# A change to a kernel

A Trainium2 kernel in raw Bass. Each change is traced through the code before it is run; then its result is given, and at the end why.

## The inputs

From the reference program:

~~~python
kernel_name = 'mk_decoder_postln_d1_seqx_r4_445c36'
~~~

The reference program's inputs, by name, type and shape:

~~~text
x: float32 [4, 512, 512]
ctx_1024: float32 [4, 512, 256]
L0_attn_log_decay: float32 [16]
L0_attn_Wq: float32 [512, 512]
L0_attn_Wk: float32 [512, 512]
L0_attn_Wv: float32 [512, 512]
L0_attn_Wo: float32 [512, 512]
L0_attn_Wg1: float32 [512, 32]
L0_attn_Wg2: float32 [32, 512]
L0_attn_norm_w: float32 [512]
L0_xattn_Wq: float32 [128, 256]
L0_xattn_bq: float32 [128]
L0_xattn_Wk: float32 [128, 256]
L0_xattn_bk: float32 [128]
L0_ffn_gate_w: float32 [512, 1536]
L0_ffn_up_w: float32 [512, 1536]
L0_ffn_down_w: float32 [1536, 512]
L0_ffn_gate_scale: float32 [1536]
L0_ffn_up_scale: float32 [1536]
L0_ffn_down_scale: float32 [512]
~~~

## The kernel

This version passes the check below. Parts that the changes do not touch are left out, as marked.

~~~python
from contextlib import ExitStack
import concourse.bass as bass
from concourse import mybir
F32 = mybir.dt.float32
F32R = mybir.dt.float32r
F16 = mybir.dt.float16
BF16 = mybir.dt.bfloat16
U32 = mybir.dt.uint32
I32 = mybir.dt.int32
ALU = mybir.AluOpType
ACT = mybir.ActivationFunctionType
AX_X = mybir.AxisListType.X
P = 128
B, N, D = 4, 512, 512
H, HD = 16, 32
C = N // P
K = D // P
G = K
J = P // HD
CTX = 256
KC = CTX // P
FF = 1536
FT = FF // P
# ... lines 24 to 32 left out
def f32v(ap):
    return ap.bitcast(F32)
def build(nc, x, ctx_in, ld, wq, wk, wv, wo, wg1, wg2, nw, xwq, xbq, xwk, xbk,
# ... lines 36 to 43 left out
    with ExitStack() as top:
        def sem(name):
            return top.enter_context(nc.semaphore(name))
        def sb(name, shape, dt=F32, stack=top):
            return stack.enter_context(nc.sbuf_tensor(name, shape, dt))
        bank = [top.enter_context(nc.psum_tensor(f"bank{i}", [P, 512], F32)) for i in range(8)]
        ident = sb("ident", [P, P])
        wgu = sb("wgu", [P, 2, K, FF], F16)
# ... lines 52 to 57 left out
        with ExitStack() as ph:
            def s1(name, shape, dt=F32):
                return sb(name, shape, dt, ph)
# ... lines 61 to 64 left out
            xt_hi = s1("xt_hi", [P, K, N], F32R)
            xt_lo = s1("xt_lo", [P, K, N], F32R)
            qt_hi = s1("qt_hi", [P, N], F32R)
            qt_lo = s1("qt_lo", [P, N], F32R)
            kt_hi = s1("kt_hi", [P, N], F32R)
            kt_lo = s1("kt_lo", [P, N], F32R)
            v = s1("v", [P, C, D])
            probs = s1("probs", [P, C, J, P])
            qf = s1("qf", [P, N])
            kf = s1("kf", [P, N])
# ... lines 75 to 81 stand in the diff
            state = s1("state", [P, C - 1, HD])
            decay = s1("decay", [P, G, J, P])
            qdec = s1("qdec", [P, G, P])
            kdec_t = s1("kdec_t", [P, H])
            head_rows = s1("head_rows", [P, J])
            ramp_p = s1("ramp_p", [P, 1])
# ... lines 88 to 101 stand in the diff
            mv = s1("mv", [P, C, 2])
            var_e = s1("var_e", [P, C])
            rstd = s1("rstd", [P, C])
            ldb = s1("ldb", [P, H])
            ldp = s1("ldp", [P, G])
            nw_p = s1("nw_p", [P, K])
            wq_raw = wdn[:, 4:12, :].rearrange("p f d -> p (f d)").bitcast(F32).rearrange("p (k d) -> p k d", k=K)
# ... lines 109 to 115 stand in the diff
            diff = osq[:, 1, :]
            ramp_i = qd[:, 0, 0, :].bitcast(I32)
            ramp = qd[:, 0, 1, :]
            wv_loaded, wo_loaded = sem("wv_loaded"), sem("wo_loaded")
            FIRST, REST = slice(0, P), slice(P, D)
# ... lines 121 to 137 left out
            b5_ps, b5_done, g1h_done = sem("b5_ps"), sem("b5_done"), sem("g1h_done")
            qhi_done, q_split, khi_done, k_split = sem("qhi_done"), sem("q_split"), sem("khi_done"), sem("k_split")
            qd_ready = sem("qd_ready")
            sc_ps, probs_done, pv_done, og_done = sem("sc_ps"), sem("probs_done"), sem("pv_done"), sem("og_done")
            state_step, sq_ready, ss_ps, ss_done = sem("state_step"), sem("sq_ready"), sem("ss_ps"), sem("ss_done")
            rs_ready, rs_wide_done, bc_ps, bc_done = sem("rs_ready"), sem("rs_wide_done"), sem("bc_ps"), sem("bc_done")
            oth_done, ot_done, wo_ps, y_done = sem("oth_done"), sem("ot_done"), sem("wo_ps"), sem("y_done")
# ... lines 145 to 159 left out
            SC_BANK = (2, 3, 6, 7)
# ... lines 161 to 163 left out
            def b5_use(name, g):
                return B5_ORDER.index((name, g))
# ... lines 166 to 169 left out
            def b5_read(b, n):
                return 1 + B5_USES * b + n + 1
            def heads(b, nb):
# ... lines 173 to 213 stand in the diff
                        ("q", 0, 0), ("k", 0, 0), ("q_split", 0, 0), ("setup", 0, 4), ("k_split", 0, 0),
                        ("v", 0, 0), ("v", 0, 1), ("setup", 0, 5), ("q_decay", 0, 0), ("v", 0, 2), ("prep", 0, 0),
                        ("v", 0, 3), ("k_turned", 0, 0), ("g1", 0), ("wo", 0), ("tables", 0)]
            def last_batch():
                b, g = B - 1, G - 1
                st = heads(b, None)
                weights = st.index(("k", b, g)) + 1
# ... lines 221 to 235 stand in the diff
                    stage(*st)
                with eng.Fori(0, B - 1) as i:
                    for st in heads(i, i + 1) + outputs_and_values(i, i + 1):
                        stage(*st)
                for st in last_batch():
                    if st[0] == "X":
# ... lines 242 to 262 left out
        with ExitStack() as ph:
# ... lines 264 to 301 left out
            xp_ps, xp_done, xhi_done, exp_done = sem("xp_ps"), sem("xp_done"), sem("xhi_done"), sem("exp_done")
# ... lines 303 to 311 left out
            def share(first, end, quarter):
                return [first + (end - first) * (quarter + i) // 4 for i in range(2)]
            def sq_piece(n):
                i, f4, k = n // (3 * K), n // K % 3, n % K
                dst = (fu_hi, fu_lo)[n // FT][:, n % FT, :].bitcast(BF16)
                return dst, wgu[:, i, k, f4 * 512:(f4 + 1) * 512]
            CT, QK, AT, XM, X2T = 0, KC, KC + 10, KC + 14, KC + 18
            def en_use(m):
                return KC + 2 + 4 * (m // 2) + m % 2
            def x1t_use(t):
# ... lines 322 to 329 stand in the diff
                return XP_USES * b + n + 1
            def xp_read(b, n):
                return 2 + XP_USES * b + n + 1
            def xhi(b, n):
                return len(HIGHS) * b + HIGHS.index(n) + 1
            X_STAGES = [[], [("ctx",)], [("qk",)], [("en", 0, 1)], [("x1t", 0, 1)], [("en", 2, 3)], [("x1t", 2, 3)],
                        [("at", 0, 1)], [("at", 2, 3)], [("xm", 0)], [("xm", 1)], [("xm", 2), ("xm", 3)],
                        [("x2t", 0, 1)], [("x2t", 2, 3)], [], []]
# ... lines 338 to 364 left out
            def sync_phase2(sp):
                def first_loads():
                    sp.wait_ge(pa_ps, pa_result(B - 1, pa_use("v", C - 1)))
# ... lines 368 to 374 left out
                def later_loads():
                    sp.wait_ge(pa_ps, PA_USES * (B + 1))
# ... lines 377 to 448 left out
            def scalar_phase2(act):
# ... lines 450 to 454 left out
                def x_stage(b, st):
# ... lines 456 to 490 left out
                    elif st[0] == "x2t":
                        for t in st[1:]:
                            high(b, X2T + t, x2t_hi[:, :, t * P:(t + 1) * P], blocks(b, X2T + t), func=ACT.Copy,
                                 scale=X2_SCALE)
                def fuse_high(i, f):
                    act.wait_ge(gu_done, 2 + i * FT + f + 1)
                    nc.scalar.activation(fu_hi[:, f, :], fu[:, f % 2, :], ACT.Copy).then_inc(fhi_done, 1)
# ... lines 498 to 510 left out
            def tensor_phase2(pe):
                def column_norms():
                    pe.wait_ge(const2, 3)
                    pe.wait_ge(og_done, 1 + B * G)
                    for n in range(SQ):
# ... lines 516 to 522 left out
                        for f in range(4):
                            col = (k * 2 + i) * FT + f4 * 4 + f
                            mm = nc.tensor.matmul(bank[4][:, col:col + 1], sq_piece(n)[0][:, f * P:(f + 1) * P],
                                                  ones[:], start=True, stop=True)
                    mm.then_inc(norms_done, 1)
                def three(out_, a_hi, a_lo, b_hi, b_lo, ks):
                    for k in ks:
                        for q, (a, bb) in enumerate(((a_hi, b_hi), (a_hi, b_lo), (a_lo, b_hi))):
# ... lines 531 to 538 stand in the diff
                def x_stage(b, st):
                    if st[0] == "weights":
                        pe.wait_ge(xw_loaded, 32)
                        pe.wait_ge(qkv_done, qkv_read(B - 1, pa_use("q", G - 1)))
                        for i in range(2):
                            for k in range(KC):
                                mm = nc.tensor.transpose(bank[0][:, (i * KC + k) * P:(i * KC + k + 1) * P],
                                                         xw_raw[:, i, k * P:(k + 1) * P], ident[:])
                        mm.then_inc(xw_ps, 1)
                    elif st[0] == "norms":
                        column_norms()
                    elif st[0] == "ctx":
                        if isinstance(b, int):
                            pe.wait_ge(xw_done, 2)
                            pe.wait_ge(qkv_done, QKV_USES * B)
                        pe.wait_ge(cn_loaded, 16 * (b + 1))
                        for k in range(KC):
                            turn(b, CT + k, lambda t: cn[:, t, k * P:(k + 1) * P], range(C))
# ... lines 557 to 563 stand in the diff
                        for t in st[1:]:
                            pe.wait_ge(x1_loaded[t], 16 * (b + 1))
                            turn(b, x1t_use(t), lambda k: x1n[:, t, k * P:(k + 1) * P], range(K))
                    elif st[0] == "en":
# ... lines 568 to 574 stand in the diff
                    elif st[0] == "at":
                        for m in st[1:]:
                            pe.wait_ge(xp_done, xp_read(b, en_use(m)))
                            turn(b, AT + m, lambda k: att[:, m, k * P:(k + 1) * P], range(K))
                    elif st[0] == "xm":
# ... lines 580 to 586 stand in the diff
                    elif st[0] == "x2t":
                        for t in st[1:]:
                            pe.wait_ge(x2_ready, b * C + t + 1)
                            turn(b, X2T + t, lambda k: x2n[:, t, k * P:(k + 1) * P], range(K))
                def inner_tile(i, f):
                    if f == 0:
                        pe.wait_ge(xp_done, xp_read(i, X2T + C - 1))
                    pe.wait_ge(gu_done, i * FT + f + 1)
                    for w, (first_bank, ready) in enumerate(((0, g_ps), (2, u_ps))):
                        for k in range(K):
                            for q, xt in enumerate((x2t_hi, x2t_lo)):
                                mm = nc.tensor.matmul(bank[first_bank + f % 2][:], wgu[:, w, k, f * P:(f + 1) * P],
                                                      xt[:, k, :], start=(k + q == 0), stop=(k == K - 1 and q == 1))
                        mm.then_inc(ready, 1)
                def down_tile(i, t):
# ... lines 602 to 605 left out
                    for f in range(FT):
                        if t == 0 and f >= FT - 2:
                            pe.wait_ge(flo_done, 2 + i * FT + f + 1)
                        for q, fa in enumerate((fu_hi, fu_lo)):
                            mm = nc.tensor.matmul(bank[4 + t % 2][:], fa[:, f, t * P:(t + 1) * P], wdn[:, f, :],
                                                  start=(f + q == 0), stop=(f == FT - 1 and q == 1))
                    mm.then_inc(dn_ps, 1)
# ... lines 613 to 769 left out
        with nc.Block() as block:
# ... lines 771 to 834 left out
            def _(pool):
                def set_up(part):
# ... lines 837 to 849 left out
                    elif part == 3:
                        for k in range(K):
                            pool.wait_ge(wvo_hi_done, k + 1)
                            nc.gpsimd.tensor_tensor(w_lo["wv"][:, k, :], wv_raw[:, k, :], f32v(w_hi["wv"][:, k, :]),
                                                    ALU.subtract).then_inc(wlo_done, 1)
# ... lines 855 to 871 left out
                def stage(name, b, *a):
# ... lines 873 to 875 left out
                    if name == "wo":
                        for k in range(K):
                            pool.wait_ge(wvo_hi_done, K + k + 1)
                            nc.gpsimd.tensor_tensor(w_lo["wo"][:, k, :], wo_raw[:, k, :], f32v(w_hi["wo"][:, k, :]),
                                                    ALU.subtract).then_inc(wlo_done, 1)
                    elif name == "prep":
# ... lines 882 to 890 left out
                        nc.gpsimd.tensor_tensor(dst, piece, magic[:, r % 2, :], ALU.subtract).then_inc(prep_done, 1)
                    elif name == "q_decay":
                        g = a[0]
                        m = b * G + g
                        if g >= 2 or not isinstance(b, int):
                            pool.wait_ge(pv_done, 4 * (m - 1))
                        if isinstance(b, int) and g == 0:
                            pool.wait_ge(tables_done, 1)
                        pool.wait_ge(qkv_done, qkv_read(b, pa_use("q", g)))
                        nc.gpsimd.tensor_tensor(
                            qd[:, g % 2, :, :], qf[:, P:N].rearrange("p (c s) -> p c s", c=C - 1),
# ... lines 902 to 908 stand in the diff
                        n = b * C + c + 1
                        pool.wait_ge(mv_ready, n)
# ... lines 911 to 917 left out
            def _(act):
                def set_up(part):
# ... lines 920 to 926 left out
                    elif part == 3:
                        act.wait_ge(ramps_done, 3)
                        act.wait_ge(ldp_loaded, 16 * J)
                        nc.scalar.activation(kdec_t[:], ldb[:], ACT.Exp, scale=ramp_p[:, 0:1])
                        for g in range(G):
                            mm = nc.scalar.activation(qdec[:, g, :], ramp, ACT.Exp, scale=ldp[:, g:g + 1],
                                                      bias=ldp[:, g:g + 1])
                        mm.then_inc(tables_done, 1)
                def stage(name, b, *a):
# ... lines 936 to 951 left out
                    elif name == "x":
                        t = a[0]
                        act.wait_ge(pa_ps, pa_result(b, t))
                        nc.scalar.activation(xt_hi[:, :, t * P:(t + 1) * P],
                                             bank[x_bank(b, t)][:].rearrange("p (k c) -> p k c", k=K), ACT.Copy
                                             ).then_inc(xth_done, 1)
                    elif name in ("q", "k", "v"):
                        n = pa_use(name, a[0])
                        m = b * G + a[0]
# ... lines 961 to 968 stand in the diff
                    elif name == "q_split":
                        m = b * G + a[0]
                        act.wait_ge(qkv_done, qkv_read(b, pa_use("q", a[0])))
                        if a[0] > 0 or not isinstance(b, int):
                            act.wait_ge(sc_ps, m)
                        nc.scalar.activation(qt_hi[:], qf[:], ACT.Copy).then_inc(qhi_done, 1)
                    elif name == "k_split":
                        act.wait_ge(qkv_done, qkv_read(b, pa_use("k", a[0])))
                        nc.scalar.activation(kt_hi[:], kf[:], ACT.Copy).then_inc(khi_done, 1)
                    elif name == "g1":
                        act.wait_ge(b5_ps, b5_result(b, b5_use("g1", 0)))
                        nc.scalar.activation(g1_st[:], bank[5][:], ACT.Copy).then_inc(g1h_done, 1)
# ... lines 981 to 987 stand in the diff
                        if isinstance(b, int) and b == 0 and a[0] == 0:
                            act.wait_ge(tables_done, 1)
                        turned = bank[5][:, 0:(C - 1) * P].rearrange("p (c s) -> p c s", c=C - 1)
                        for j in range(J):
                            h = a[0] * J + j
                            r = slice(j * HD, (j + 1) * HD)
                            mm = nc.scalar.activation(kn[:, :, r], turned[:, :, r], ACT.Identity,
                                                      scale=kdec_t[:, h:h + 1])
# ... lines 996 to 1003 stand in the diff
                        n = b * G + g + 1
                        act.wait_ge(rs_ready, n)
                        act.wait_ge(bc_ps, n)
                        nc.scalar.activation(rs_wide[:].rearrange("p c (j e) -> p (c j) e", j=J),
# ... lines 1008 to 1019 stand in the diff
                pe.sem_inc(pa_ps, PA_USES)
                pe.sem_inc(wo_ps, 1)
# ... lines 1022 to 1031 stand in the diff
                        pe.wait_ge(b5_done, b5_read(b, b5_use("state", g)))
                    span = slice(c * P, (c + 1) * P)
                    for j in range(J):
                        cols = slice((g * J + j) * HD, (g * J + j + 1) * HD)
                        mm = nc.tensor.matmul(bank[4][j * HD:(j + 1) * HD, span], v[:, c, cols], probs[:, c, j, :],
                                              start=(c == 0), stop=(c == 0), skip_group_check=True)
                    if c >= 1:
                        for j in range(J):
                            r = slice(j * HD, (j + 1) * HD)
                            mm = nc.tensor.matmul(bank[4][r, span], state[r, c - 1, :], qd[r, g % 2, c - 1, :],
                                                  start=False, stop=True, skip_group_check=True)
                    mm.then_inc(pv_done, 1)
                def stage(name, b, *a):
                    first_batch = isinstance(b, int) and b == 0
                    if name == "x":
# ... lines 1047 to 1054 left out
                        for k in range(K):
                            mm = nc.tensor.transpose(bank[x_bank(b, t)][:, k * P:(k + 1) * P],
                                                     xy[:, t, k * P:(k + 1) * P], ident[:])
                        mm.then_inc(pa_ps, 1)
                    elif name in ("q", "k"):
# ... lines 1060 to 1071 left out
                        mm.then_inc(pa_ps, 1)
                    elif name == "v":
# ... lines 1074 to 1076 left out
                        for k in range(K):
                            if first_batch and t == 0:
                                pe.wait_ge(wlo_done, k + 1)
                            for i, (xt, wt) in enumerate(((xt_hi, w_hi), (xt_hi, w_lo), (xt_lo, w_hi))):
                                mm = nc.tensor.matmul(bank[n % 2][:], xt[:, k, t * P:(t + 1) * P], wt["wv"][:, k, :],
                                                      start=(k + i == 0), stop=(k == K - 1 and i == 2))
                        mm.then_inc(pa_ps, 1)
                    elif name == "g1":
                        if first_batch:
                            pe.wait_ge(wlo_done, K + 2)
                        pe.wait_ge(b5_done, b5_free(b, b5_use("g1", 0)))
                        for k in range(K):
                            for i, (wt, xt) in enumerate(((wg1_a, xt_hi), (wg1_b, xt_lo))):
                                mm = nc.tensor.matmul(bank[5][:], wt[:, k, :], xt[:, k, :],
                                                      start=(k + i == 0), stop=(k == K - 1 and i == 1))
                        mm.then_inc(b5_ps, 1)
                    elif name == "scores":
                        g = a[0]
                        m = b * G + g
                        pe.wait_ge(q_split, m + 1)
                        pe.wait_ge(k_split, m + 1)
                        pe.wait_ge(probs_done, 1 + J * m)
                        if g == 0:
                            pe.wait_ge(y_done, 1 + C * b)
                        for c in range(C):
                            ch = slice(c * P, (c + 1) * P)
                            for i, (kt, qt) in enumerate(((kt_hi, qt_hi), (kt_hi, qt_lo), (kt_lo, qt_hi))):
                                for j in range(J):
                                    r = slice(j * HD, (j + 1) * HD)
                                    mm = nc.tensor.matmul(bank[SC_BANK[j]][:, ch], kt[r, ch], qt[r, ch],
                                                          start=(i == 0), stop=(i == 2))
                        mm.then_inc(sc_ps, 1)
                    elif name == "values":
                        values(b, *a)
                    elif name == "k_turned":
                        g = a[0]
                        pe.wait_ge(qkv_done, qkv_read(b, pa_use("k", g)))
                        pe.wait_ge(b5_done, b5_free(b, b5_use("kn", g)))
                        for c in range(C - 1):
                            mm = nc.tensor.transpose(bank[5][:, c * P:(c + 1) * P], kf[:, c * P:(c + 1) * P], ident[:])
                        mm.then_inc(b5_ps, 1)
                    elif name == "state":
# ... lines 1119 to 1124 stand in the diff
                                cols = slice((g * J + j) * HD, (g * J + j + 1) * HD)
                                mm = nc.tensor.matmul(bank[5][j * HD:(j + 1) * HD, c * HD:(c + 1) * HD],
                                                      kn[:, c, j * HD:(j + 1) * HD], v[:, c, cols],
                                                      start=True, stop=True)
                        mm.then_inc(b5_ps, 1)
# ... lines 1130 to 1135 stand in the diff
                        pe.wait_ge(head_rows_step, 1 + J)
                        pe.wait_ge(wqk_lo_done, 4)
# ... lines 1138 to 1145 stand in the diff
                        mm.then_inc(ss_ps, 1)
# ... lines 1147 to 1173 stand in the diff
            @block.vector
            def _(dve):
                def in_two_parts(n, w, w_raw, part, cols):
# ... lines 1177 to 1179 left out
                    nc.vector.tensor_tensor(w_lo[w][:, :, cols], w_raw[:, :, cols], f32v(w_hi[w][:, :, cols]),
                                            ALU.subtract).then_inc(wqk_lo_done, 1)
                def set_up(part):
                    if part == 0:
                        dve.sem_inc(b5_done, 1)
                        dve.sem_inc(probs_done, 1)
# ... lines 1186 to 1191 stand in the diff
                        dve.wait_ge(head_rows_step, 1)
                        for j in range(J):
# ... lines 1194 to 1209 left out
                    elif part == 5:
# ... lines 1211 to 1219 left out
                        for k in range(K):
                            nc.vector.tensor_scalar(wo_raw[:, k, :], wo_raw[:, k, :], nw_p[:, k:k + 1],
                                                    GROUP_SCALE ** 0.5 / 2, ALU.mult, ALU.mult).then_inc(wo_scaled, 1)
                def x1(b, c):
                    dve.wait_ge(rstd_ready, b * C + c + 1)
                    nc.vector.tensor_scalar(xy[:, c, :], xy[:, c, :], mv[:, c, 0:1], rstd[:, c:c + 1],
                                            ALU.subtract, ALU.mult).then_inc(x1_ready, 1)
                def stage(name, b, *a):
# ... lines 1228 to 1240 left out
                    elif name == "x":
# ... lines 1242 to 1244 left out
                        nc.vector.tensor_tensor(xt_lo[sl], bank[x_bank(b, t)][:].rearrange("p (k c) -> p k c", k=K),
                                                f32v(xt_hi[sl]), ALU.subtract).then_inc(xt_done, 1)
                    elif name == "q_split":
                        dve.wait_ge(qhi_done, b * G + a[0] + 1)
                        nc.vector.tensor_tensor(qt_lo[:], qf[:], f32v(qt_hi[:]), ALU.subtract).then_inc(q_split, 1)
                    elif name == "k_split":
                        dve.wait_ge(khi_done, b * G + a[0] + 1)
                        nc.vector.tensor_tensor(kt_lo[:], kf[:], f32v(kt_hi[:]), ALU.subtract).then_inc(k_split, 1)
                    elif name == "g1":
                        dve.wait_ge(g1h_done, b + 1)
                        q = slice(HD, 2 * HD)
                        nc.vector.tensor_tensor(g1_st[q, :], bank[5][q, :], f32v(g1_st[q, :]), ALU.subtract
                                                ).then_inc(b5_done, 1)
# ... lines 1258 to 1261 left out
                    elif name == "probs":
                        g = a[0]
                        dve.wait_ge(sc_ps, b * G + g + 1)
                        for j in range(J):
                            nc.vector.tensor_tensor(
                                probs[:, :, j, :], bank[SC_BANK[j]][:].rearrange("p (c s) -> p c s", c=C),
                                decay[:, g, j, :].unsqueeze(1).to_broadcast([P, C, P]), ALU.mult
                                ).then_inc(probs_done, 1)
                    elif name == "state":
                        g = a[0]
                        m = b * G + g
                        dve.wait_ge(b5_ps, b5_result(b, b5_use("state", g)))
                        nc.vector.tensor_copy(state[:, 0, :], bank[5][:, 0:HD]).then_inc(state_step, 1)
                        for c in range(1, C - 1):
                            dve.wait_ge(state_step, 2 * m + c)
                            nc.vector.scalar_tensor_tensor(
                                out=state[:, c, :], in0=state[:, c - 1, :], scalar=qdec[:, g, P - 1:P],
                                in1=bank[5][:, c * HD:(c + 1) * HD], op0=ALU.mult, op1=ALU.add
                                ).then_inc((state_step, b5_done)[c // (C - 2)], 1)
                    elif name == "gated":
                        g = a[0]
                        if g == 0:
# ... lines 1284 to 1290 stand in the diff
                        g = a[0]
                        dve.wait_ge(ss_ps, b * G + g + 1)
                        nc.vector.tensor_scalar(ss_e[:, g, :], bank[4][:, 0:C * J], EPS * GROUP_SCALE, None, ALU.add
                                                ).then_inc(ss_done, 1)
# ... lines 1295 to 1307 stand in the diff
                        dve.wait_ge(wo_ps, 1 + n)
                        dve.wait_ge(y_loaded[c], 16 * (b + 1))
                        nc.vector.tensor_tensor(xy[:, c, :], bank[6 + c % 2][:], xy[:, c, :], ALU.add
# ... lines 1311 to 1324 left out
def kernel(**inputs):
# ... lines 1326 to 1331 left out
    for name in _INS:
        a = _np.ascontiguousarray(inputs[name])
        arrays[f"in_{name}_dram"] = a
        args.append(nc.dram_tensor(f"in_{name}_dram", a.shape, _mybir.dt.from_np(a.dtype), kind="ExternalInput").ap())
    args.append(nc.dram_tensor("out_0_dram", (B, N, D), _mybir.dt.float32, kind="ExternalOutput").ap())
# ... lines 1337 to 1339 left out
~~~

## The check

Each version is built for the chip and then run in the instruction-level simulator with its race detector on. The run must end, and the outputs must be finite and agree with the reference within bounds. A version can fail by a data race, a semaphore race, a deadlock, NaN or inf, wrong values, a read of memory that it has not written, or a refusal by the build. The simulator fills memory that was never written with NaN and refuses most reads of bytes that still belong to an earlier tile. The race detector takes semaphore waits and drains, with what follows from them, as order. Queue order serves between TensorE's matmuls and transposes, except in the row-tile case below; on another engine it does not order a compute instruction's write after an earlier compute instruction's read, whatever the distance. It also counts as data races, when nothing orders them, two engines on one PSUM bank and 32-partition quadrant, reads included; two matmuls from different row tiles of one tiling mode into one bank and quadrant; and two Pool instructions in which different Q7 cores both read or both write the same 16 partitions, the cores being counted from each operand's start partition. A wait on an engine's compute instruction covers its earlier compute instructions. Most reads of SBUF or PSUM bytes last written under another tensor's name are refused, padding included.

## Change 1, to the kernel above

~~~diff
--- before.py
+++ after.py
@@ -75,7 +75,7 @@
             qd = s1("qd", [P, 2, C - 1, P])
             kn = s1("kn", [P, C - 1, P])
             g1_st = s1("g1_st", [P, N], F32R)
-            gt = s1("gt", [P, C, P])
+            gt = qf[:]
             wg1_a = s1("wg1_a", [P, K, P], F32R)
             wg1_b = s1("wg1_b", [P, K, P], F32R)
             wg2_st = s1("wg2_st", [P, D], F32R)
@@ -88,14 +88,14 @@
             ramp_pi = s1("ramp_pi", [P, 1], I32)
             raw = s1("raw", [P, 2, 512])
             magic = s1("magic", [P, 2, 512])
-            rs_wide = s1("rs_wide", [P, C, P])
+            osq = s1("osq", [P, C, P])
+            rs_wide = osq
             w_hi["wo"] = s1("wo_hi", [P, K, D], F32R)
             w_lo["wo"] = s1("wo_lo", [P, K, D], F32R)
-            og = s1("og", [P, G, N])
-            ot_hi = s1("ot_hi", [P, 2, K, P], F32R)
-            ot_lo = s1("ot_lo", [P, 2, K, P], F32R)
+            og = s1("og", [P, 2, N])
+            ot_hi = s1("ot_hi", [P, G, N], F32R)
+            ot_lo = s1("ot_lo", [P, G, N], F32R)
             xy = s1("xy", [P, C, D])
-            osq = s1("osq", [P, C, P])
             ss_e = s1("ss_e", [P, G, C * J])
             rs = s1("rs", [P, G, C * J])
             bst = s1("bst", [P, 6])
@@ -109,7 +109,8 @@
             wk_raw = (wgu[:, 0, 1:4, :].rearrange("p k f -> p (k f)").bitcast(F32)[:, 0:K * D]
                       .rearrange("p (k d) -> p k d", k=K))
             wv_raw = probs[:].rearrange("p c j n -> p c (j n)")
-            wo_raw = og[:]
+            wo_raw = (wgu[:, 1, 1:4, :].rearrange("p k f -> p (k f)").bitcast(F32)[:, 0:K * D]
+                      .rearrange("p (k d) -> p k d", k=K))
             g1raw = raw[:, 0, :].rearrange("p (k m) -> p k m", k=K)
             g2raw = raw[:, 1, :]
             diff_i = osq[:, 0, :].bitcast(I32)
@@ -173,41 +174,39 @@
                 st = []
                 for g in range(G):
                     later = (b, g + 1) if g < G - 1 else (nb, 0)
-                    scores = [("scores", b, g)]
-                    if g >= 2:
-                        scores.append(("heads_back", b, g - 2))
-                    scores.append(("probs", b, g))
+                    scores = [("scores", b, g), ("probs", b, g)]
                     if g == G - 1 and nb is None:
                         return st + scores
                     q = [("q",) + later]
-                    st += q + scores if g == 0 else scores + q
-                    st.append(("q_decay",) + later)
+                    if g == 0:
+                        st += q + scores
+                    else:
+                        st += scores + [("ss", b, g - 1)] + q
+                    st += [("q_decay",) + later, ("state", b, g), ("q_split",) + later]
                     if g >= 1:
-                        st.append(("ss", b, g - 1))
-                    st += [("state", b, g), ("q_split",) + later]
+                        st.append(("wide", b, g - 1))
                     if g in (1, 3):
                         st.append(("prep", b, (2, 5)[g // 2]))
                     st.append(("k",) + later)
+                    if g >= 1:
+                        st.append(("heads_back", b, g - 1))
                     for c in range(C):
                         if g == G - 2 and nb is not None:
                             st.append(("x", nb, c))
+                        if c == C - 1:
+                            st.append(("gate", b, g))
                         st.append(("values", b, g, c))
                         if c == 0:
                             st.append(("k_split",) + later)
-                        if c == 1:
-                            st.append(("gate", b, g))
-                    st.append(("gated", b, g))
-                    st.append(("k_turned",) + later)
-                    if g >= 1:
-                        st.append(("wide", b, g - 1))
-                    st.append(("prep", b, (1, 3, 4, 6)[g]))
+                        if c == 1 and g >= 1:
+                            st.append(("ot", b, g - 1))
+                    st += [("gated", b, g), ("k_turned",) + later, ("prep", b, (1, 3, 4, 6)[g])]
                 return st
             def outputs_and_values(b, nb):
                 g = G - 1
-                return [("g1", nb), ("ss", b, g), ("v", nb, 0), ("heads_back", b, g - 1), ("prep", b, 7),
-                        ("wide", b, g), ("v", nb, 1), ("heads_back", b, g), ("ot", b, 0), ("ot", b, 1),
-                        ("v", nb, 2), ("out", b, 0), ("prep", b, 8), ("ot", b, 2), ("v", nb, 3), ("out", b, 1),
-                        ("ot", b, 3), ("out", b, 2), ("prep", nb, 0), ("out", b, 3), ("end", b)]
+                return [("v", nb, 0), ("ss", b, g), ("g1", nb), ("wide", b, g), ("v", nb, 1), ("prep", b, 7),
+                        ("v", nb, 2), ("heads_back", b, g), ("ot", b, g), ("v", nb, 3), ("out", b, 0), ("prep", b, 8),
+                        ("out", b, 1), ("out", b, 2), ("prep", nb, 0), ("out", b, 3), ("end", b)]
             def first_batch_start():
                 return [("setup", 0, 0), ("masks", 0, 0), ("masks", 0, 1), ("x", 0, 0), ("x", 0, 1), ("setup", 0, 1),
                         ("x", 0, 2), ("x", 0, 3), ("setup", 0, 2), ("masks", 0, 2), ("masks", 0, 3), ("setup", 0, 3),
@@ -221,15 +220,15 @@
                 ctx = st.index(("values", b, g - 1, 2))
                 return [("X", "first loads")] + st[:weights] + [("X", "loads"), ("X", "weights")] + st[weights:ctx] + [
                     ("X", "ctx")] + st[ctx:] + [
-                    ("X", "qk"), ("ss", b, g - 1), ("state", b, g), ("prep", b, 5), ("X", "en", 0, 1), ("gate", b, g),
-                    ("values", b, g, 0), ("values", b, g, 1), ("values", b, g, 2), ("values", b, g, 3),
-                    ("gated", b, g), ("X", "x1t", 0, 1), ("ss", b, g), ("wide", b, g - 1), ("prep", b, 6),
-                    ("X", "en", 2, 3), ("heads_back", b, g - 1), ("X", "x1t", 2, 3), ("prep", b, 7),
-                    ("wide", b, g), ("heads_back", b, g), ("X", "at", 0, 1), ("X", "at", 2, 3), ("prep", b, 8),
-                    ("ot", b, 0), ("ot", b, 1), ("out", b, 0), ("X", "squares", 0), ("X", "xm", 0),
-                    ("out", b, 1), ("ot", b, 2), ("X", "squares", 1), ("X", "xm", 1), ("ot", b, 3),
+                    ("ss", b, g - 1), ("X", "qk"), ("state", b, g), ("prep", b, 5), ("wide", b, g - 1), ("X", "en", 0, 1),
+                    ("heads_back", b, g - 1), ("values", b, g, 0), ("values", b, g, 1), ("ot", b, g - 1),
+                    ("values", b, g, 2), ("gate", b, g), ("values", b, g, 3), ("gated", b, g),
+                    ("X", "x1t", 0, 1), ("ss", b, g), ("X", "en", 2, 3), ("prep", b, 6), ("wide", b, g),
+                    ("X", "x1t", 2, 3), ("prep", b, 7), ("X", "at", 0, 1), ("heads_back", b, g), ("ot", b, g),
+                    ("X", "at", 2, 3), ("prep", b, 8),
+                    ("out", b, 0), ("X", "squares", 0), ("X", "xm", 0), ("out", b, 1), ("X", "squares", 1), ("X", "xm", 1),
                     ("X", "squares", 2), ("X", "xm", 2), ("X", "squares", 3), ("X", "xm", 3), ("out", b, 2),
-                    ("X", "x2t", 0, 1), ("out", b, 3), ("X", "norms"), ("X", "x2t", 2, 3), ("end", b),
+                    ("X", "x2t", 0, 1), ("out", b, 3), ("X", "x2t", 2, 3), ("X", "norms"), ("end", b),
                     ("X", "scales")]
             def run(eng, stage, x_stage, inner_tile, down_tile, tail=None):
                 for st in first_batch_start():
@@ -322,8 +321,13 @@
                 return KC + 4 + 4 * (t // 2) + t % 2
             HIGHS = ([CT + k for k in range(KC)] + [QK, QK + 1] + [x1t_use(t) for t in range(C)]
                      + [AT + m for m in range(C)] + [X2T + t for t in range(C)])
+            EN0 = KC + 2
+            def first_x(b):
+                return isinstance(b, int) and b == 0
             def xp(b, n):
-                return bank[(0 if isinstance(b, int) and b == 0 else 6) + n % 2]
+                if first_x(b):
+                    return bank[n % 2 if n < EN0 else n % 4]
+                return bank[6 + n % 2]
             def xp_result(b, n):
                 return XP_USES * b + n + 1
             def xp_free(b, n):
@@ -531,8 +535,15 @@
                             mm = nc.tensor.matmul(out_, a(k), bb(k), start=(k == 0 and q == 0),
                                                   stop=(k == len(ks) - 1 and q == 2))
                     return mm
+                def wait_for_bank(b, n):
+                    if not first_x(b) or n < EN0 + 2:
+                        pe.wait_ge(xp_done, xp_free(b, n))
+                    elif n < EN0 + 4:
+                        pe.wait_ge(probs_done, 1 + J * G * B)
+                    else:
+                        pe.wait_ge(xp_done, xp_read(b, n - 4))
                 def turn(b, n, src, ks):
-                    pe.wait_ge(xp_done, xp_free(b, n))
+                    wait_for_bank(b, n)
                     for k in ks:
                         mm = nc.tensor.transpose(xp(b, n)[:, k * P:(k + 1) * P], src(k), ident[:])
                     mm.then_inc(xp_ps, 1)
@@ -557,7 +568,7 @@
                     elif st[0] == "qk":
                         pe.wait_ge(xp_done, xp_read(b, CT + KC - 1))
                         for i in range(2):
-                            pe.wait_ge(xp_done, xp_free(b, QK + i))
+                            wait_for_bank(b, QK + i)
                             three(xp(b, QK + i)[:], lambda k: xw_hi[:, i, k, :], lambda k: xw_lo[:, i, k, :],
                                   lambda k: ct_hi[:, k, :], lambda k: ct_lo[:, k, :], range(KC)).then_inc(xp_ps, 1)
                     elif st[0] == "x1t":
@@ -568,7 +579,7 @@
                         if st[1] == 0:
                             pe.wait_ge(xp_done, xp_read(b, QK + 1))
                         for m in st[1:]:
-                            pe.wait_ge(xp_done, xp_free(b, en_use(m)))
+                            wait_for_bank(b, en_use(m))
                             mc = slice(m * P, (m + 1) * P)
                             three(xp(b, en_use(m))[:], lambda k: qk_hi[:, 0, mc], lambda k: qk_lo[:, 0, mc],
                                   lambda k: qk_hi[:, 1, :], lambda k: qk_lo[:, 1, :], range(1)).then_inc(xp_ps, 1)
@@ -580,7 +591,7 @@
                         t = st[1]
                         if t == 0:
                             pe.wait_ge(xp_done, xp_read(b, AT + C - 1))
-                        pe.wait_ge(xp_done, xp_free(b, XM + t))
+                        wait_for_bank(b, XM + t)
                         tc = slice(t * P, (t + 1) * P)
                         three(xp(b, XM + t)[:], lambda k: x1t_hi[:, k, tc], lambda k: x1t_lo[:, k, tc],
                               lambda k: att_hi[:, k, :], lambda k: att_lo[:, k, :], range(K)).then_inc(xp_ps, 1)
@@ -902,7 +913,7 @@
                             qdec[:, g, :].unsqueeze(1).to_broadcast([P, C - 1, P]), ALU.mult).then_inc(qd_ready, 1)
                     elif name == "ss":
                         g = a[0]
-                        pool.wait_ge(ss_done, b * G + g + 1)
+                        pool.wait_ge(ss_done, 1 + b * G + g + 1)
                         nc.gpsimd.tensor_tensor(rs[:, g, :], ss_e[:, g, :], neg_half[:], ALU.pow).then_inc(rs_ready, 1)
                     elif name == "out":
                         c = a[0]
@@ -961,8 +972,7 @@
                         dst = {"q": qf[:], "k": kf[:], "v": v[:, a[0], :]}[name]
                         act.wait_ge(pa_ps, pa_result(b, n))
                         if name == "q" and (a[0] > 0 or not isinstance(b, int)):
-                            act.wait_ge(q_split, m)
-                            act.wait_ge(qd_ready, m)
+                            act.wait_ge(og_done, 1 + m - 1)
                         if name == "k" and (a[0] > 0 or not isinstance(b, int)):
                             act.wait_ge(k_split, m)
                         nc.scalar.activation(dst, bank[n % 2][:], ACT.Silu).then_inc(qkv_done, 1)
@@ -981,7 +991,7 @@
                     elif name == "gated":
                         n = b * G + a[0] + 1
                         act.wait_ge(og_done, 1 + n)
-                        nc.scalar.activation(osq[:], og[:, a[0], :].rearrange("p (c s) -> p c s", c=C), ACT.Square
+                        nc.scalar.activation(osq[:], og[:, a[0] % 2, :].rearrange("p (c s) -> p c s", c=C), ACT.Square
                                              ).then_inc(sq_ready, 1)
                     elif name == "k_turned":
                         act.wait_ge(b5_ps, b5_result(b, b5_use("kn", a[0])))
@@ -996,8 +1006,10 @@
                         mm.then_inc(b5_done, 1)
                     elif name == "gate":
                         act.wait_ge(b5_ps, b5_result(b, b5_use("gate", a[0])))
-                        act.wait_ge(og_done, b * G + a[0] + 1)
-                        nc.scalar.activation(gt[:], bank[5][:].rearrange("p (c d) -> p c d", c=C), ACT.Tanh, scale=0.5
+                        if not isinstance(b, int) or b < B - 1 or a[0] < G - 1:
+                            act.wait_ge(q_split, b * G + a[0] + 2)
+                            act.wait_ge(qd_ready, b * G + a[0] + 2)
+                        nc.scalar.activation(gt, bank[5][:], ACT.Tanh, scale=0.5
                                              ).then_inc(b5_done, 1)
                     elif name == "wide":
                         g = a[0]
@@ -1008,12 +1020,10 @@
                                              rs[:, g, :].unsqueeze(2).to_broadcast([P, C * J, HD]), ACT.Copy
                                              ).then_inc(rs_wide_done, 1)
                     elif name == "ot":
-                        c = a[0]
-                        if c == 0:
-                            act.wait_ge(bc_done, 1 + G * (b + 1))
-                        act.wait_ge(wo_ps, 1 + b * C + max(c - 1, 0))
-                        nc.scalar.activation(ot_hi[:, c % 2, :, :], og[:, :, c * P:(c + 1) * P], ACT.Copy
-                                             ).then_inc(oth_done, 1)
+                        g = a[0]
+                        act.wait_ge(bc_done, 1 + b * G + g + 1)
+                        act.wait_ge(wo_ps, 1 + b * C)
+                        nc.scalar.activation(ot_hi[:, g, :], og[:, g % 2, :], ACT.Copy).then_inc(oth_done, 1)
                 run(act, stage, *scalar_phase2(act))
             @block.tensor
             def _(pe):
@@ -1022,10 +1032,7 @@
                 pe.sem_inc(bc_ps, 1)
                 def values(b, g, c):
                     if c == 0:
-                        if g == 0:
-                            pe.wait_ge(bc_done, 1 + b * G)
-                        else:
-                            pe.wait_ge(ss_done, b * G + g)
+                        pe.wait_ge(ss_done, 1 + b * G + g)
                         pe.wait_ge(probs_done, 1 + J * (b * G + g + 1))
                     if c == 1:
                         pe.wait_ge(qd_ready, b * G + g + 1)
@@ -1119,6 +1126,7 @@
                         g = a[0]
                         if g == 0:
                             pe.wait_ge(qkv_done, qkv_read(b, V0 + C - 1))
+                            pe.wait_ge(bc_done, 1 + b * G)
                         pe.wait_ge(b5_done, b5_free(b, b5_use("state", g)))
                         for c in range(C - 1):
                             for j in range(J):
@@ -1130,6 +1138,8 @@
                     elif name == "gate":
                         g = a[0]
                         pe.wait_ge(b5_done, b5_free(b, b5_use("gate", g)))
+                        if g >= 1:
+                            pe.wait_ge(bc_done, 1 + b * G + g)
                         nc.tensor.matmul(bank[5][:], wg2_st[:, g * P:(g + 1) * P], g1_st[:], start=True, stop=True
                                          ).then_inc(b5_ps, 1)
                     elif name == "tables":
@@ -1138,8 +1148,6 @@
                     elif name == "ss":
                         g = a[0]
                         pe.wait_ge(sq_ready, b * G + g + 1)
-                        if g in (1, 2):
-                            pe.wait_ge(bc_done, 1 + b * G + g)
                         for c in range(C):
                             mm = nc.tensor.matmul(bank[4][:, c * J:(c + 1) * J], osq[:, c, :], head_rows[:],
                                                   start=True, stop=True)
@@ -1147,27 +1155,29 @@
                     elif name == "heads_back":
                         g = a[0]
                         pe.wait_ge(rs_wide_done, b * G + g + 1)
-                        if g < 2:
-                            pe.wait_ge(og_done, 1 + b * G + g + 2)
-                        elif g == 2:
-                            pe.wait_ge(ss_done, G * (b + 1))
+                        if g < G - 1:
+                            pe.wait_ge(b5_done, b5_read(b, b5_use("state", g + 1)))
+                        elif isinstance(b, int) and b == B - 1:
+                            pe.wait_ge(b5_done, b5_read(b, b5_use("gate", g)))
                         else:
-                            pe.wait_ge(bc_done, 1 + b * G + g)
+                            pe.wait_ge(b5_done, b5_read(b + 1, b5_use("g1", 0)))
                         for c in range(C):
-                            mm = nc.tensor.transpose(bank[4][:, c * P:(c + 1) * P], rs_wide[:, c, :], ident[:])
+                            mm = nc.tensor.transpose(bank[5][:, c * P:(c + 1) * P], rs_wide[:, c, :], ident[:])
                         mm.then_inc(bc_ps, 1)
                     elif name == "out":
                         c = a[0]
                         if first_batch or not isinstance(b, int):
                             pe.wait_ge(wlo_done, 2 * K + 2)
-                        pe.wait_ge(ot_done, b * C + c + 1)
                         if c == 0:
+                            pe.wait_ge(ot_done, b * G + G - 1)
                             pe.wait_ge(probs_done, 1 + J * G * (b + 1))
                         if c >= 2:
                             pe.wait_ge(y_done, 1 + b * C + c - 1)
                         for k in range(K):
+                            if c == 0 and k == K - 1:
+                                pe.wait_ge(ot_done, b * G + G)
                             for i, (ot, wt) in enumerate(((ot_hi, w_hi), (ot_hi, w_lo), (ot_lo, w_hi))):
-                                mm = nc.tensor.matmul(bank[6 + c % 2][:], ot[:, c % 2, k, :], wt["wo"][:, k, :],
+                                mm = nc.tensor.matmul(bank[6 + c % 2][:], ot[:, k, c * P:(c + 1) * P], wt["wo"][:, k, :],
                                                       start=(k + i == 0), stop=(k == K - 1 and i == 2))
                         mm.then_inc(wo_ps, 1)
                 run(pe, stage, *tensor_phase2(pe))
@@ -1186,6 +1196,7 @@
                         dve.sem_inc(y_done, 1)
                         dve.sem_inc(og_done, 1)
                         dve.sem_inc(bc_done, 1)
+                        dve.sem_inc(ss_done, 1)
                         for t in range(C):
                             dve.sem_inc(x1_stored[t], 16)
                         nc.vector.memset(head_rows[:], 0.0).then_inc(head_rows_step, 1)
@@ -1284,7 +1295,7 @@
                             dve.wait_ge(wlo_done, 2 * K + 2)
                         dve.wait_ge(b5_done, b5_read(b, b5_use("gate", g)))
                         dve.wait_ge(pv_done, C * (b * G + g + 1))
-                        nc.vector.scalar_tensor_tensor(out=og[:, g, :], in0=gt[:].rearrange("p c s -> p (c s)"),
+                        nc.vector.scalar_tensor_tensor(out=og[:, g % 2, :], in0=gt,
                                                        scalar=1.0, in1=bank[4][:], op0=ALU.add, op1=ALU.mult
                                                        ).then_inc(og_done, 1)
                     elif name == "ss":
@@ -1295,13 +1306,13 @@
                     elif name == "heads_back":
                         g = a[0]
                         dve.wait_ge(bc_ps, 1 + b * G + g + 1)
-                        nc.vector.tensor_tensor(og[:, g, :], og[:, g, :], bank[4][:], ALU.mult
+                        nc.vector.tensor_tensor(og[:, g % 2, :], og[:, g % 2, :], bank[5][:], ALU.mult
                                                 ).then_inc(bc_done, 1)
                     elif name == "ot":
-                        c = a[0]
-                        dve.wait_ge(oth_done, b * C + c + 1)
-                        nc.vector.tensor_tensor(ot_lo[:, c % 2, :, :], og[:, :, c * P:(c + 1) * P],
-                                                f32v(ot_hi[:, c % 2, :, :]), ALU.subtract).then_inc(ot_done, 1)
+                        g = a[0]
+                        dve.wait_ge(oth_done, b * G + g + 1)
+                        nc.vector.tensor_tensor(ot_lo[:, g, :], og[:, g % 2, :], f32v(ot_hi[:, g, :]), ALU.subtract
+                                                ).then_inc(ot_done, 1)
                     elif name == "out":
                         c = a[0]
                         n = b * C + c + 1
~~~

### Trace

1. Hunks in order.
   - `gt` becomes a view of `qf`; `rs_wide` becomes `osq`.
   - `og` goes to 2 slots; `ot_hi`/`ot_lo` go to `[P, G, N]`.
   - `wo_raw` moves into `wgu[:, 1, 1:4]`.
   - `heads`, `outputs_and_values` and `last_batch` are reordered, and `ot` becomes per group.
   - `xp` of the first X batch uses banks 0-3 from use 4, with `wait_for_bank`.
   - Pool `ss` counts one more, and DVE gives `ss_done` a start of 1.
   - ACT `q` drops `q_split, m` and `qd_ready, m` for `og_done, 1 + m - 1`. `gate` gains two waits.
   - PE `values`, `state`, `gate`, `ss`, `heads_back` and `out` change waits; `heads_back` moves from bank 4 to bank 5.
   - DVE `gated`, `heads_back` and `ot` use the slot `g % 2`.

2. Space and views. `gt` -2 KiB, `rs_wide` -2, `og` -4, `ot_hi`/`ot_lo` +8: net 0. The `wo_raw` view has 3·1536 f16 = 9216 B and uses 8192 B, so it fits. In `gated`, `in0=gt` is SBUF and `in1` is PSUM, which is legal for VectorE. Do prep writes hit `wo_raw`? Pool `wo` follows `prep 0`, whose destination is left out. Later preps follow a DVE `gated` that waits `wlo_done, 2 * K + 2`, through `ss_done`, so reads of `wo_raw` are over.

3. `osq` as `rs_wide`. `wide(g)` waits `rs_ready`, which follows DVE `ss` and PE's read of `osq`. `gated(g+1)` on ACT waits DVE `gated(g+1)`, issued after DVE `heads_back(g)`, which waited `bc_ps`. PE's transposes of the wide rows are over. Closed by `dve.wait_ge(bc_ps, 1 + b * G + g + 1)`.

4. Bank 4. `ss_done` starts at 1; DVE `ss(m)` makes it m+2. `values` with `1 + b * G + g` asks for `ss(m-1)`, and m=0 passes on the start value. Pool asks for m+2. Both counts agree.

5. Bank 5. `heads_back(g)` for g<3 waits for the `state` read of g+1. The next use, `gate(g+1)`, waits `bc_done >= 1+bG+g+1`, and `heads_back(m)` makes it m+2. For g=3 it waits for next batch's `g1` read; the following `state(b+1,0)` waits `bc_done >= 1+(b+1)G`. The last batch waits for `gate(3)`. PE, ACT and DVE meet no uncovered pair. The order state, gate, kn per group is kept.

6. `og` slots. DVE `ot(g)` reads slot g%2 and DVE `gated(g+2)` writes it. Queue order does not serve here. `gated(g+2)` waits `pv_done`; PE's `values(g+2)` waited `probs_done` from DVE `probs(g+2)`, issued after `ot(g)`. Ordered. ACT's read is covered by `oth_done`. `ot_hi` reuse waits `wo_ps, 1 + b * C`, the previous batch's four outs. `out(0)` asks `ot_done` bG+3 and then bG+4 before k=3, which matches.

7. X banks. Uses 4,5 fall on banks 0,1 after uses 2,3. Uses 6,7 fall on banks 2,3, closed by `probs_done, 1 + J * G * B`. Use 8 waits for the read of 4. `inner_tile` waits for use 23. The consumers of `en` are left out, but both possible engines run `en` before `x1t`.

8. Deadlock trial, group 1. PE: scores, ss(0), q(2), state(1), k(2), heads_back(0), values 0-2, gate(1), values 3, k_turned(2). `ss(0)` needs ACT `gated(0)`, earlier on ACT. `heads_back(0)` needs DVE `state(1)`, listed earlier. ACT `gate(1)` needs `q_split >= 3` and `qd_ready >= 3`, both from group 2's stages listed earlier; Pool `q_decay(2)` needs `pv_done >= 4`. No cycle. Last batch: `gate(3)` adds no wait, and ACT `gated(2)` already waited for DVE's read of `gt`; `gate(2)` waited for all readers of q(3).

9. `qf`, steady state. `q(m)` overwrites the tanh of m-2 and needs `gated(m-2)`, which makes `og_done` m. The wait `1 + m - 1` = m fits. Is the reader of q(m-1) also done? It is if a gate written between q(m-1) and q(m) waited for it: `gate(m-2)` waits `q_split >= m` and `qd_ready >= m`. For m=5, `gate(3)` does this. For m=2, `gate(0)` does.

10. `qf`, first trip. m=1, `q(0,1)` in the loop at i=0: the wait is `og_done >= 1`, met by `dve.sem_inc(og_done, 1)`. There is no `gate(-1)`. The removed waits were `q_split >= 1` and `qd_ready >= 1`. The readers of q(0) are `q_split(0,0)` on ACT and on DVE, and Pool `q_decay(0,0)`, which reads `qf[:, P:N]`.

11. DVE reader: `setup 5` on DVE follows `q_split(0,0)` and increments `wo_scaled`. ACT must take scaled `wo_raw` before rounding it (that wait is left out). PE `tables` waits `wqk_lo_done`, also from DVE. This reader is probably covered.

12. Pool reader: what of Pool after `q_decay(0,0)` reaches ACT before `q(0,1)`? Pool order is setup 5, q_decay, prep 0, wo. PE `g1` waits `wlo_done, K + 2`: K come from part 3 and the other 2 before q_decay, since the `wo` increments bring the total to 2K+2. PE `tables` names only DVE counts. `qd_ready` is first waited by PE `values(0,0,1)`, after `q(0,1)`. `wlo_done, 2 * K + 2` is waited at `gated` and `out`, later still. ACT's own `pa_ps` wait brings PE and what PE has waited for, by the printed lines nothing of Pool from `q_decay` on. So ACT's Silu write of `qf` has no printed order after Pool's read. The ACT stages at 936-951, PE's `q` at 1060-1071 and any ordering by the loop entry are left out.

13. Phase-2 tensors reuse phase-1 addresses and `qf` now lives to `gated(3)`; that layout is left out and undecided.

14. Weighing: counts, banks and slots close. The one place where a removed wait has no successor is `q(0,1)` against `q_decay(0,0)`, a read by Pool and a write by ScalarE of the same `qf` bytes. The forecast is a data race at the first trip, tempered by left-out stages that may carry an order. Values would likely be right in time, but the detector judges order.

Verdict before the run: it fails with a data race (chance of passing: 46 in 100).

### Result

The version failed with a data race.

~~~text
RaceCondition: Single-core race (core 0)
WRITE(qf) without proper synchronization with prior op READ(qf) which is Pool instruction #36, but this WRITE is only synchronized with Pool instructions through #35.
Prior Instruction I-437 :  PL TensorTensor wait:S[qkv_done]>=1 out=[dt.float32@qd_set:[[768, 128], [1, 384]]] in=[dt.float32@qf_set+128:[[512, 128], [1, 384]], dt.float32@qdec_set:[[512, 128], [0, 3], [1, 128]]] op=AluOpType.mult  update:S[qd_ready]++1
Current Instruction I-1104 : ACT Activation wait:S[og_done]>=R[Activation_tmp_1101] out=[dt.float32@qf_set:[[512, 128], [1, 512]]] in=[dt.float32@bank0_set:[[512, 128], [1, 512]], 0, 1, 0] func=ActivationFunctionType.Silu  update:S[qkv_done]++1
~~~

## Trying a fix

Steps 10, 12 and 14 found it: `q(0,1)` (I-1104) overwrites `qf` under `og_done` alone, while Pool #36, `q_decay(0,0)` (I-437), reads it; ACT is synchronized only through #35. Group 1 must again wait for `q_split` and `qd_ready`, covering both engines' readers.

~~~diff
--- before.py
+++ after.py
@@ -974,4 +974,7 @@
                         if name == "q" and (a[0] > 0 or not isinstance(b, int)):
                             act.wait_ge(og_done, 1 + m - 1)
+                            if a[0] == 1:
+                                act.wait_ge(q_split, m)
+                                act.wait_ge(qd_ready, m)
                         if name == "k" and (a[0] > 0 or not isinstance(b, int)):
                             act.wait_ge(k_split, m)
~~~

At `q(0,1)` m is 1, so the waits name exactly `q_split(0,0)` on DVE and `q_decay(0,0)` on Pool; the former also covers ACT's own read of `qf`. Both stages stand earlier in the list, and in later batches `gate(b-1,3)` already asked for the same counts, so no deadlock is added. The remaining risk is a second fault hidden behind this one, in the left-out phase-2 address overlay or the `xp_done` counts with four banks. Chance of passing: 70 in 100.

The patched version passed the check.

The run confirms that the two waits for group 1 order the `qf` overwrite and that no further fault shows; the patched version was not run on a chip. It did not test the `q_split` wait alone, so the message shows only the `qd_ready` one to be needed. This cures the fault and keeps the buffer sharing. It gives up freedom only at the first trip, since `gate(b-1,3)` already asks for both counts later.

## Why change 1 failed

The rule is the checker's, that a write needs a wait covering the other engine's read. Before the change, `act.wait_ge(q_split, m)` and `act.wait_ge(qd_ready, m)` supplied it for each such `q`.

The Trainium skill's big-picture page also calls unsynchronized engines sharing memory a real hazard. A chip could therefore overwrite `qf` under a late Pool, although the stages between leave slack (not run).

The trace in hindsight. Steps 10 and 12 decided it: "There is no `gate(-1)`", and "no printed order after Pool's read". One reason in step 2 is false: "through `ss_done`" does not hold for the first batch's prep 1. `heads` gives group 0 no `ss` stage, so Pool runs that prep before its first `ss_done` wait, and the waits inside `prep` are left out. The passing run shows no fault there, and the forecast did not rest on it. Step 12 admitted that ACT and PE lines were left out, and the failing run settles that nothing there ordered the pair. Step 11's "probably covered" and step 12's split of the `wlo_done` counts rested partly on lines left out. The message does not judge the VectorE reader, and the patched version waits for it anyway. Step 7's consumers of `en` and step 13's layout were open, and the passing run shows no fault there.

To carry over. When a buffer gains a second use and its reader waits are exchanged for a later-stage semaphore, compute the new wait for the first trip. A set-up increment can meet it before the stage that carries the order indirectly has ever run.
